# A change to a kernel

A Trainium2 kernel in raw Bass. Each change is traced through the code before it is run; then its result is given, and at the end why.

## The inputs

From the reference program:

~~~python
kernel_name = 'mk_seq_postln_d1_jaxref_r8_0b10b1'
~~~

The reference program's inputs, by name, type and shape:

~~~text
L0_attn_x: float32 [4, 1024, 128]
L0_attn_W_qkv: float32 [128, 3072]
L0_attn_W_f: float32 [64, 64]
L0_attn_b_f: float32 [64]
L0_attn_W_out: float32 [1024, 128]
L0_attn_b_out: float32 [128]
L0_ffn_W_exp: float32 [128, 512]
L0_ffn_b_exp: float32 [512]
L0_ffn_up_weights: float32 [9, 256, 2, 2]
L0_ffn_up_bias: float32 [512]
L0_ffn_down_weights: float32 [9, 256, 2, 2]
L0_ffn_W_con: float32 [512, 128]
L0_ffn_b_con: float32 [128]
L0_ffn_down_bias: float32 [128]
~~~

## The kernel

This version passes the check below. Parts that the changes do not touch are left out, as marked.

~~~python
import concourse.bass as bass
from concourse import mybir
from contextlib import ExitStack
def postln_linear_attention_butterfly_ffn_kernel(
    nc: bass.Bass,
    x: bass.AP,
    W_qkv: bass.AP,
    W_f: bass.AP,
    b_f: bass.AP,
    W_out: bass.AP,
    b_out: bass.AP,
    W_exp: bass.AP,
# ... lines 13 to 20 left out
):
# ... lines 22 to 25 left out
    BATCH, N, C = x.shape
    D = W_f.shape[0]
    HD = W_out.shape[0]
    HID = W_exp.shape[1]
    STAGES = up_weights.shape[0]
    PAIRS = HD // 128
    TILES = N // 128
    CH = 512
# ... lines 34 to 96 stand in the diff
        for use in order:
            ring_of[use] = len(ring_of)
    desk_of = {("wq",): 0, ("v", 0): 1, ("v", 1): 2, ("wcon",): 3}
    for s in range(SLOTS):
        order = []
# ... lines 102 to 119 left out
    xs_view = x.rearrange("b (t p) c -> b p t c", p=128)
    out_view = out.rearrange("b (h t p) c -> (b h) p t c", p=128, h=CHUNKS)
    ctx = ExitStack()
    with ctx:
        def sb(name, shape, dt=fp32):
            return ctx.enter_context(nc.sbuf_tensor(name, shape, dt))
        def pb(name):
            return ctx.enter_context(nc.psum_tensor(name, [128, CH], fp32))
        def sem(name):
            return ctx.enter_context(nc.semaphore(name))
        wq_h = sb("wq_h", [128, HD], fp32r)
        wq_l = sb("wq_l", [128, HD], fp32r)
        wk_h = sb("wk_h", [128, HD], fp32r)
        wk_l = sb("wk_l", [128, HD], fp32r)
# ... lines 134 to 145 left out
        part_b = sb("part_b", [128, 1])
# ... lines 147 to 157 left out
        ln_eps = sb("ln_eps", [128, 1])
        scratch = sb("scratch", [128, 1])
# ... lines 160 to 167 stand in the diff
        kx = sb("kx", [128, HD])
        ksum_cols = sb("ksum_cols", [128, PAIRS, 32])
        m_h = sb("m_h", [128, PAIRS, C], fp32r)
# ... lines 171 to 177 stand in the diff
        late = sb("late", [128, 2, CH])
        attnT, yT = late[:, 0, :], late[:, 1, :]
# ... lines 180 to 188 left out
        hid_l = sb("hid_l", [128, HT, CH], fp32r)
        y = sb("y", [128, 2, QUADS, C])
        y_up = sb("y_up", [128, HID])
        y_bias = sb("y_bias", [128, HT])
# ... lines 193 to 211 stand in the diff
        ring = [pb(f"ring{i}") for i in range(3)]
        spread_ps = pb("spread_ps")
        attn_ps = pb("attn_ps")
        kx_both = ctx.enter_context(nc.psum_tensor("kx_ps", [128, 2 * CH], fp32))
        kx_ps = [kx_both[:, 0:CH], kx_both[:, CH:2 * CH]]
        desk = pb("desk")
# ... lines 218 to 222 left out
        s_bf = sem("bf_loaded")
        s_bias = sem("biases_loaded")
# ... lines 225 to 231 stand in the diff
        s_cu = sem("coef_up_loaded")
        s_cd = sem("coef_dn_loaded")
        s_zero = sem("zeroed")
        s_wfz = sem("wf_zeroed")
        s_const = sem("constants_made")
# ... lines 237 to 251 left out
        s_xTh = sem("xT_hi")
        s_xTl = sem("first_xT_lo")
        s_made = sem("ring_bank_made")
# ... lines 255 to 262 stand in the diff
        s_r = sem("recip_done")
        s_rh = sem("recip_hi")
        s_rp = sem("recip_parts_done")
        s_rb = sem("recip_spread")
# ... lines 267 to 277 left out
        s_up = sem("up_butterfly")
        s_ub = sem("up_bias_butterfly")
        s_dn = sem("down_butterfly")
# ... lines 281 to 286 left out
        s_yo = sem("y_normalised")
        s_out = [sem(f"out_{i}_stored") for i in range(2)]
# ... lines 289 to 298 stand in the diff
            def column(dst, src):
                sp.dma_start(dst, src.rearrange("(p o) -> p o", o=1)).then_inc(s_bias, 16)
            def weights(part, done):
                cols = slice(part * HD, (part + 1) * HD)
                sp.dma_start(wqkv_raw[:, cols], W_qkv[:, cols]).then_inc(done, 16)
            for half in range(2):
                cols = slice(HD + half * CH, HD + (half + 1) * CH)
                sp.dma_start(wqkv_raw[:, cols], W_qkv[:, cols]).then_inc(s_wk[half], 16)
# ... lines 307 to 309 left out
            for h in range(2):
                sp.dma_start(bf_col[h * D:(h + 1) * D, :], b_f.rearrange("(p o) -> p o", o=1)).then_inc(s_bf, 16)
            weights(2, s_wv)
            sp.wait_ge(s_zero, 1)
            wo = W_out.rearrange("(a h e) c -> h e a c", h=2, e=D)
            for h in range(2):
                sp.dma_start(wout_diag[h * D:(h + 1) * D, :, h, :], wo[h, :, :, :]).then_inc(s_wout, 16)
            sp.dma_start(y_up[:, :], W_exp).then_inc(s_wffn, 16)
            for i in range(HT):
# ... lines 319 to 357 stand in the diff
            column(bdn_raw[:, :], down_bias)
# ... lines 359 to 371 stand in the diff
            for i in range(2):
                sp.wait_ge(s_out[i], 16 * (ALLCH // 2))
        @block.gpsimd
        def _(pool):
            g = nc.gpsimd
            g.memset(wf_diag[:, :], 0.0).then_inc(s_wfz, 1)
            g.memset(ident[:, :], 0.0).then_inc(s_const, 1)
            pool.wait_ge(s_const, 1)
# ... lines 380 to 386 left out
            g.memset(head_mask[:, :, :], 0.0).then_inc(s_const, 1)
            pool.wait_ge(s_const, 3)
            for part in range(2):
                for half in range(2):
                    rows = head_mask[half * D:(half + 1) * D, :, :]
                    g.affine_select(out=rows, in_=rows, compare_op=ALU.not_equal, fill=1.0,
# ... lines 393 to 401 stand in the diff
                    m = member[st][:, i, :].rearrange("p (hi b lo) -> p hi b lo", b=2, lo=1 << st)
                    g.affine_select(out=m, in_=m, compare_op=ALU.not_equal, fill=1.0, base=-(i << st),
# ... lines 404 to 429 stand in the diff
                                ALU.add).then_inc(s_ve[i], 1)
                pool.wait_ge(s_ve[i], n + 1)
                g.tensor_tensor(rstd[i][:, :], var_eps[i][:, :], minus_half[:, :].to_broadcast([128, QUADS]),
# ... lines 433 to 436 left out
            for s in range(SLOTS):
                if s == WEIGHTS_SLOT:
                    pool.wait_ge(s_wuh, 1)
# ... lines 440 to 448 stand in the diff
        def _(pe):
            t_ = nc.tensor
            def product(dst, pairs, start, stop):
# ... lines 452 to 454 left out
            def split(dst, lhs, rhs, start=True, stop=True):
                (lh, ll), (rh, rl) = lhs, rhs
                return product(dst, [(lh, rh), (lh, rl), (ll, rh)], start, stop)
# ... lines 458 to 464 left out
            def take_ring(use):
                if ring_of[use] >= 3:
                    pe.wait_ge(s_taken, ring_of[use] - 2)
# ... lines 468 to 483 left out
            def project_k(kt, half):
                b, t = kt // TILES, kt % TILES
                if half == 0 and t % QUADS == 0:
                    pe.wait_ge(s_xTh, CHUNKS * b + t // QUADS + 1)
                    if b:
                        pe.wait_ge(s_dtaken, desk_of["x", b, t // QUADS] + 1)
                    else:
                        pe.wait_ge(s_xTl, t // QUADS + 1)
                take_ring(("k", kt, half))
# ... lines 493 to 533 stand in the diff
                take_desk(("maps", b, half))
                pe.wait_ge(s_kxc, b + 1)
# ... lines 536 to 544 left out
                last.then_inc(s_dmade, 1)
            def spread(a):
                b, c, p = a // STEPS, a % STEPS // PAIRS, a % PAIRS
# ... lines 548 to 558 stand in the diff
                if c == 0 and p % (PAIRS // 2) == 0:
                    pe.wait_ge(s_dtaken, desk_of["maps", b, p // (PAIRS // 2)] + 1)
                if p == 0 and a:
                    pe.wait_ge(s_atc, a // PAIRS)
                pe.wait_ge(s_qnh, a + 1)
                pe.wait_ge(s_qnl, a + 1)
                split(attn_ps[:, :], (m_h[:, p, :], m_l[:, p, :]), (qn_h[:, a % NRING, :], qn_l[:, a % NRING, :]),
                      p == 0, p == PAIRS - 1).then_inc(s_at, 1)
# ... lines 567 to 582 left out
            def up_tile(f):
# ... lines 584 to 590 left out
                cols = slice(i * 128, (i + 1) * 128)
# ... lines 592 to 627 left out
            transpose_tiles(kx_ps[1], lambda i: xs[0][:, QUADS + i, :]).then_inc(s_xp, 1)
            transpose_weights(0, desk).then_inc(s_dmade, 1)
            transpose_weights(1, ring[2]).then_inc(s_wT, 1)
            pe.wait_ge(s_wh, 2)
# ... lines 632 to 649 stand in the diff
                    add_attn(a)
                for i in q_steps(s)[:1]:
# ... lines 652 to 673 stand in the diff
                    up_tile(f)
                if s in XT_SLOT:
                    transpose_x(*XT_SLOT[s])
                if s == 1:
# ... lines 678 to 684 stand in the diff
                if s == 3:
                    pe.wait_ge(s_wout, 32)
# ... lines 687 to 700 left out
        def _(act):
            a_ = nc.scalar
# ... lines 703 to 706 left out
            def hi(dst, src, done):
                a_.activation(dst, src, ACT.Copy).then_inc(done, 1)
            def k_relu(kt, half):
                act.wait_ge(s_made, ring_of["k", kt, half] + 1)
                if half == 0 and kt >= KRING:
                    act.wait_ge(s_kxt, 2 * (kt - KRING) + 2)
                    k_summed(act, (kt - KRING) // TILES, (kt - KRING) % TILES)
                a_.activation(k[kt % KRING][:, half * CH:(half + 1) * CH], bank(("k", kt, half))[:, :],
                              ACT.Relu).then_inc(s_taken, 1)
# ... lines 716 to 726 left out
            def kx_copy(b):
                act.wait_ge(s_kxt, 2 * TILES * (b + 1))
                if b:
                    act.wait_ge(s_dmade, desk_of["maps", b - 1, 1] + 1)
                a_.activation(kx[:, :], kx_both[:, :], ACT.Copy).then_inc(s_kxc, 1)
            def m_hi(b, half):
                act.wait_ge(s_dmade, desk_of["maps", b, half] + 1)
                if b:
                    act.wait_ge(s_at, STEPS * b - (PAIRS // 2 if half == 0 else 0))
                pairs = slice(half * (PAIRS // 2), (half + 1) * (PAIRS // 2))
# ... lines 737 to 748 stand in the diff
            def attn_copy(n):
                act.wait_ge(s_at, PAIRS * (n + 1))
                if n:
                    act.wait_ge(s_dmade, desk_of["attn", n - 1] + 1)
                a_.activation(attnT[:, :], attn_ps[:, :], ACT.Identity, bias=bout_col[:, :]).then_inc(s_atc, 1)
            def x1T_hi(n):
                act.wait_ge(s_dmade, desk_of["x1", n] + 1)
# ... lines 756 to 758 left out
            def gelu(f):
# ... lines 760 to 766 left out
                if i == 0 and n:
                    act.wait_ge(s_made, ring_of["down", n - 1] + 1)
                hi(hid_h[:, i, :], hid[:, f % 2, :], s_hh)
            def yT_copy(n):
                act.wait_ge(s_made, ring_of["down", n] + 1)
                if n:
                    act.wait_ge(s_dmade, desk_of["y", n - 1] + 1)
                a_.activation(yT[:, :], bank(("down", n))[:, :], ACT.Identity, bias=bdn_col[:, :]).then_inc(s_taken, 1)
# ... lines 775 to 781 stand in the diff
            act.wait_ge(s_bf, 48)
            act.wait_ge(s_bfz, 1)
            hi(bf_h[:, :], bf_row[:, :], s_bfh)
# ... lines 785 to 800 stand in the diff
                        hi(wq_h[:, half * CH:(half + 1) * CH], fold[:, :], s_wh)
                for a in spreads(s)[:1]:
# ... lines 803 to 821 stand in the diff
                    yT_copy(DOWN_SLOT[s])
                for f in UPS.get(s, []):
# ... lines 824 to 840 left out
                if s == WEIGHTS_SLOT:
                    act.wait_ge(s_up, 3 * STAGES)
                    hi(wup_h[:, :], y_up[:, :], s_wuh)
                    act.wait_ge(s_dmade, desk_of["wdn",] + 1)
# ... lines 845 to 848 left out
        def _(dve):
            v = nc.vector
# ... lines 851 to 872 stand in the diff
                    v.tensor_tensor(term_bias[:, 1, :], w[:, :, 1], desk[:, HT:2 * HT], ALU.mult).then_inc(s_dtaken, 1)
                    dve.wait_ge(s_dtaken, desk_of["bias", st] + 1)
                else:
                    dve.wait_ge(s_ub, 3 * st)
                    half = 1 << (st - LOCAL)
                    yb = y_bias[:, :].rearrange("p (hi i lo) -> p hi i lo", i=2, lo=half)
                    for i in range(2):
                        if half == 1:
                            v.tensor_tensor(term_bias[:, i, :].rearrange("p (hi b) -> p hi b", b=2),
                                            w[:, :, i].rearrange("p (hi b) -> p hi b", b=2),
                                            yb[:, :, i, :].to_broadcast([128, HT // 2, 2]), ALU.mult).then_inc(s_ub, 1)
                        else:
                            v.tensor_tensor(term_bias[:, i, :].rearrange("p (b lo) -> p b lo", b=2),
                                            w[:, :, i].rearrange("p (b lo) -> p b lo", b=2),
                                            yb[:, 0, i:i + 1, :].to_broadcast([128, 2, half]), ALU.mult).then_inc(s_ub, 1)
                dve.wait_ge(s_ub, 3 * st + (1 if st < LOCAL else 2))
                v.memset(scratch[:, :], 0.0)
                if st < LOCAL:
                    v.tensor_tensor(y_bias[:, :], term_bias[:, 0, :], term_bias[:, 1, :], ALU.add).then_inc(s_ub, 2)
                else:
                    v.tensor_tensor(y_bias[:, :], term_bias[:, 0, :], term_bias[:, 1, :], ALU.add).then_inc(s_ub, 1)
            def k_sum(kt):
                b, t = kt // TILES, kt % TILES
                dve.wait_ge(s_taken, ring_of["k", kt, 1] + 1)
                if t == 1:
# ... lines 898 to 925 stand in the diff
                lo(m_l[:, pairs, :].rearrange("p a c -> p (a c)"), desk[:, :],
                   m_h[:, pairs, :].rearrange("p a c -> p (a c)"), s_dtaken)
            def normalise_q(a):
                dve.wait_ge(s_rb, a + 1)
# ... lines 930 to 956 left out
            def residual(n):
                dve.wait_ge(s_dmade, desk_of["y", n] + 1)
                if n >= 2:
                    dve.wait_ge(s_out[n % 2], 16 * (n // 2))
                v.tensor_tensor(y[:, n % 2, :, :], desk[:, :].rearrange("p (t c) -> p t c", t=QUADS),
                                x1[:, n % X1BUF, :, :], ALU.add).then_inc(s_dtaken, 1)
                dve.wait_ge(s_dtaken, desk_of["y", n] + 1)
# ... lines 964 to 970 stand in the diff
            def hidden_lo(f):
                dve.wait_ge(s_hh, f + 1)
                lo(hid_l[:, f % HT, :], hid[:, f % 2, :], hid_h[:, f % HT, :], s_hl)
            v.memset(wout_diag, 0.0).then_inc(s_zero, 1)
# ... lines 975 to 981 stand in the diff
                lo(wk_l[:, cols], fold[:, :], wk_h[:, cols], s_wl)
            dve.wait_ge(s_bfh, 2)
            low_row = bf_rows[32:33, :].rearrange("p (h d) -> p h d", d=D)
            b_row, b_high = (r[32:33, :].rearrange("p (o d) -> p o d", o=1).to_broadcast([1, CH // D, D])
                             for r in (bf_row, bf_h.bitcast(fp32)))
            v.tensor_tensor(low_row, b_row, b_high, ALU.subtract).then_inc(s_bfl, 1)
# ... lines 988 to 1000 stand in the diff
                    ksum_mask(KSUM_SLOT[s])
                if s == 0:
                    for half, fold in enumerate([attn_ps, spread_ps]):
                        cols = slice(half * CH, (half + 1) * CH)
                        dve.wait_ge(s_wh, 3 + half)
# ... lines 1006 to 1014 stand in the diff
                    add_x(ATT_T_SLOT[s])
# ... lines 1016 to 1021 left out
                if s in ATT_T_SLOT:
# ... lines 1023 to 1030 stand in the diff
                    layer_norm_end(1, YT_SLOT[s], y[:, YT_SLOT[s] % 2, :, :], s_yo)
                if s in XT_SLOT:
                    xT_lo(*XT_SLOT[s])
                if s == 1:
# ... lines 1035 to 1041 stand in the diff
                    dve.wait_ge(s_fold, 6)
                    v.tensor_copy(vo[:, 4:8, :].rearrange("p a m -> p (a m)"), spread_ps[:, :]).then_inc(s_vod, 1)
                if s == 4:
                    dve.wait_ge(s_fold, 8)
                    v.tensor_copy(vo[:, 12:16, :].rearrange("p a m -> p (a m)"), spread_ps[:, :]).then_inc(s_vod, 1)
                    dve.wait_ge(s_const, 2)
                    v.reduce_sum(row_head[:, :], ident[:, :].rearrange("p (k i) -> p i k", i=16),
# ... lines 1049 to 1059 stand in the diff
                    v.tensor_tensor(bup_col[:, :], bup_raw[:, :], y_bias[:, :], ALU.add).then_inc(s_bc, 1)
                    dve.wait_ge(s_wdh, 1)
                    lo(wdn_l[:, :, :].rearrange("p a c -> p (a c)"), desk[:, :],
# ... lines 1063 to 1068 left out
def kernel(**inputs):
# ... lines 1070 to 1075 left out
    for name in _INS:
        a = _np.ascontiguousarray(inputs[name])
        arrays[f"in_{name}_dram"] = a
        args.append(nc.dram_tensor(f"in_{name}_dram", a.shape, _mybir.dt.from_np(a.dtype), kind="ExternalInput").ap())
    shape = inputs['L0_attn_x'].shape
    args.append(nc.dram_tensor("out_0_dram", shape, _mybir.dt.from_np(_np.dtype('float32')), kind="ExternalOutput").ap())
# ... lines 1082 to 1084 left out
~~~

## The check

Each version is built for the chip and then run in the instruction-level simulator with its race detector on. The run must end, and the outputs must be finite and agree with the reference within bounds. A version can fail by a data race, a semaphore race, a deadlock, NaN or inf, wrong values, a read of memory that it has not written, or a refusal by the build. The simulator fills memory that was never written with NaN and refuses most reads of bytes that still belong to an earlier tile. The race detector takes semaphore waits and drains, with what follows from them, as order. Queue order serves between TensorE's matmuls and transposes, except in the row-tile case below; on another engine it does not order a compute instruction's write after an earlier compute instruction's read, whatever the distance. It also counts as data races, when nothing orders them, two engines on one PSUM bank and 32-partition quadrant, reads included; two matmuls from different row tiles of one tiling mode into one bank and quadrant; and two Pool instructions in which different Q7 cores both read or both write the same 16 partitions, the cores being counted from each operand's start partition. A wait on an engine's compute instruction covers its earlier compute instructions. Most reads of SBUF or PSUM bytes last written under another tensor's name are refused, padding included.

## Change 1, to the kernel above

~~~diff
--- before.py
+++ after.py
@@ -34,63 +34,73 @@
     CHUNKS = N // CH
     STEPS = CHUNKS * PAIRS
     QUADS = CH // 128
-    QT = N // 4
+    QT = CH // 4
     HT = HID // 128
     ALLCH = BATCH * CHUNKS
     ALLT = BATCH * TILES
     NORM_EPS = 1e-6
     LN_EPS = 1e-5
-    SPREAD_AT = TILES + 2
+    FIRST = TILES // 2
+    SPREAD_AT = FIRST + PAIRS // 2 + 1
     ATTN_AT = SPREAD_AT + 1
-    K_DVE = BATCH
-    QRING = 22
+    QRING = 16
     KRING = 3
     NRING = 3
-    XBUF = 3
+    XBUF = 4
     X1BUF = 4
+    SLOTS = 47
+    def k_tiles(s):
+        if s < FIRST:
+            return [2 * s, 2 * s + 1]
+        return [s + FIRST] if s + FIRST < ALLT else []
+    def kx_tiles(s):
+        return [t for t in ([2 * s - 1, 2 * s] if s < FIRST else [s + FIRST - 1]) if 0 <= t < ALLT]
     def q_steps(s):
-        return [2 * (s - 1), 2 * (s - 1) + 1] if 1 <= s <= ALLT else []
-    def kx_tile(s):
-        return s - 1 if 1 <= s <= ALLT else None
+        a = 2 * (s - FIRST)
+        return [a, a + 1] if 0 <= a < BATCH * STEPS else []
     def spreads(s):
         a = 2 * (s - SPREAD_AT)
         return [a, a + 1] if 0 <= a < BATCH * STEPS else []
     def adds(s):
         a = 2 * (s - ATTN_AT)
         return [a, a + 1] if 0 <= a < BATCH * STEPS else []
-    KSUM_SLOT = {TILES * b + TILES + 1: b for b in range(BATCH)}
+    KSUM_SLOT = {TILES * b + FIRST + 1: b for b in range(BATCH)}
+    NORM_SLOT = {PAIRS // 2 * n + SPREAD_AT - 1: n for n in range(ALLCH)}
     MAPS_SLOT = {}
     for b in range(BATCH):
-        MAPS_SLOT[TILES * b + TILES + 1] = (b, 0)
-        MAPS_SLOT[TILES * b + TILES + 3] = (b, 1)
+        MAPS_SLOT[TILES * b + ATTN_AT - 2] = (b, 0)
+        MAPS_SLOT[TILES * b + ATTN_AT] = (b, 1)
     XT_SLOT = {}
     for b in range(1, BATCH):
-        XT_SLOT[TILES * b - 3] = (b, 0)
-        XT_SLOT[TILES * b + 2] = (b, 1)
+        XT_SLOT[TILES * (b - 1) + 2] = (b, 0)
+        XT_SLOT[TILES * (b - 1) + 5] = (b, 1)
     ATTN_LAST = [ATTN_AT + (PAIRS // 2) * (n + 1) - 1 for n in range(ALLCH)]
     ATT_T_SLOT = {ATTN_LAST[n] + 1: n for n in range(ALLCH)}
-    X1T_SLOT = {17: 0, 21: 1, 25: 2, 29: 3, 32: 4, 36: 5, 40: 6, 44: 7}
-    UPS = {18: [0], 19: [1], 20: [2], 21: [3], 22: [4], 23: [5], 24: [6], 25: [7],
-           26: [8], 27: [9], 28: [10], 29: [11], 30: [12], 31: [13], 32: [14, 15],
-           33: [16, 17], 34: [18, 19], 37: [20, 21], 38: [22, 23], 41: [24, 25], 42: [26, 27],
-           45: [28, 29, 30, 31]}
-    DOWN_SLOT = {22: 0, 26: 1, 30: 2, 33: 3, 35: 4, 39: 5, 43: 6, 46: 7}
-    YT_SLOT = {23: 0, 27: 1, 31: 2, 34: 3, 36: 4, 40: 5, 44: 6, 47: 7}
-    WEIGHTS_SLOT = 14
-    BIAS_SLOT = {4 + st: st for st in range(STAGES)}
+    X1T_SLOT = {ATTN_LAST[n] + 2: n for n in range(ALLCH)}
+    UPS = {}
+    DOWN_SLOT = {}
+    YT_SLOT = {}
+    for n in range(ALLCH):
+        per = [1, 1, 1, 1, 1, 1, 2, 4][n]
+        at = ATTN_LAST[n] + 3
+        for i in range(HT):
+            UPS.setdefault(at + i // per, []).append(HT * n + i)
+        DOWN_SLOT[at + HT // per] = n
+        YT_SLOT[at + HT // per + 1] = n
+    WEIGHTS_SLOT = 15
+    DOWN_STEP_SLOT = {5 + n: n for n in range(STAGES)}
+    BIAS_SLOT = {8 + st: st for st in range(7)}
     LOCAL = 7
-    SLOTS = 48
     ring_of = {}
     for s in range(SLOTS):
         order = []
-        if s < ALLT:
-            order.append(("k", s, 0))
+        order += [("k", kt, 0) for kt in k_tiles(s)[:1]]
+        if s in NORM_SLOT:
+            order.append(("norm", NORM_SLOT[s]))
         order += [("q", i) for i in q_steps(s)[:1]]
-        if s < ALLT:
-            order.append(("k", s, 1))
+        order += [("k", kt, 1) for kt in k_tiles(s)[:1]]
+        order += [("k", kt, half) for kt in k_tiles(s)[1:] for half in range(2)]
         order += [("q", i) for i in q_steps(s)[1:]]
-        if s in KSUM_SLOT:
-            order.append(("norm", KSUM_SLOT[s]))
         if s in DOWN_SLOT:
             order.append(("down", DOWN_SLOT[s]))
         order += [("up", f) for f in UPS.get(s, [])]
@@ -160,8 +170,8 @@
         warm = sb("warm", [128, 1])
         minus_half = sb("minus_half", [128, 1])
         xs = [sb(f"xs{i}", [128, TILES, C]) for i in range(XBUF)]
-        xT_h = sb("xT_h", [128, N], fp32r)
-        xT_l = sb("xT_l", [128, N], fp32r)
+        xT_h = sb("xT_h", [128, 2, N], fp32r)
+        xT_l = sb("xT_l", [128, 2, N], fp32r)
         q = sb("q", [128, QRING, CH])
         k = [sb(f"k{i}", [128, HD]) for i in range(KRING)]
         k_total = sb("k_total", [128, HD])
@@ -171,7 +181,7 @@
         m_l = sb("m_l", [128, PAIRS, C], fp32r)
         recip = sb("recip", [128, QT])
         recip_h = sb("recip_h", [128, QT], fp32r)
-        recip_parts = sb("recip_parts", [128, N], fp32r)
+        recip_parts = sb("recip_parts", [128, 2, CH], fp32r)
         qn = sb("qn", [128, 2, CH])
         qn_h = sb("qn_h", [128, NRING, CH], fp32r)
         qn_l = sb("qn_l", [128, NRING, CH], fp32r)
@@ -193,19 +203,17 @@
         term_bias = sb("term_bias", [128, 2, HT])
         coef_cols = sb("coef_cols", [128, STAGES, HT, 2])
         y_dn = sb("y_dn", [128, HID])
-        coef_scratch = nc.dram_tensor("coef_scratch", [2, STAGES, 2 * HID], fp32, kind="Internal").ap()
         cols_scratch = nc.dram_tensor("cols_scratch", [STAGES, HID, 2], fp32, kind="Internal").ap()
         q_flat = q[:, :, :].rearrange("p a n -> p (a n)")
-        STAGE = 6 * CH
-        wqkv_raw = q_flat[:, STAGE:STAGE + 3 * HD]
-        wT = q_flat[:, STAGE + 3 * HD:STAGE + 6 * HD]
-        wout_diag = q_flat[:, STAGE + 6 * HD:STAGE + 8 * HD].rearrange("p (a h c) -> p a h c", a=PAIRS, h=2)
+        wqkv_raw = q_flat[:, 0:3 * HD]
+        wT = q_flat[:, 3 * HD:6 * HD]
+        wout_diag = q_flat[:, 6 * HD:8 * HD].rearrange("p (a h c) -> p a h c", a=PAIRS, h=2)
         wcon_raw = qn[:, 0, :].rearrange("p (a c) -> p a c", a=HT)
         x1_flat = x1[:, :, :, :].rearrange("p r t c -> p (r t c)")
         coef_dn = x1_flat[:, 0:2 * HID]
         term_dn = [x1_flat[:, (2 + i) * HID:(3 + i) * HID] for i in range(2)]
         member = [late[:, :, :].rearrange("p r (a m) -> p (r a) m", m=128)[:, 2 * st:2 * st + 2, :] if st < 4 else
-                  xs[2][:, 2 * (st - 4):2 * (st - 4) + 2, :] for st in range(LOCAL)]
+                  xs[XBUF - 1][:, 2 * (st - 4):2 * (st - 4) + 2, :] for st in range(LOCAL)]
         coef_up = hid[:, :, :].rearrange("p r c -> p (r c)")
         y_flat = y[:, :, :, :].rearrange("p r t c -> p (r t c)")
         term_up = [y_flat[:, i * HID:(i + 1) * HID] for i in range(2)]
@@ -225,7 +233,6 @@
         s_xs = [sem(f"xs_{b}_loaded") for b in range(BATCH)]
         s_wffn = sem("ffn_weights_loaded")
         s_yb = sem("up_bias_loaded")
-        s_order = sem("coefs_reordered")
         s_cols = sem("coef_columns_reordered")
         s_ccol = sem("coef_columns_loaded")
         s_mem = sem("members_made")
@@ -255,8 +262,7 @@
         s_taken = sem("ring_bank_taken")
         s_dmade = sem("desk_made")
         s_dtaken = sem("desk_taken")
-        s_ksd = sem("k_summed_dve")
-        s_ksp = sem("k_summed_pool")
+        s_ks = sem("k_summed")
         s_kxt = sem("kx_half_added")
         s_kxc = sem("kx_copied")
         s_mh = sem("m_half_hi")
@@ -289,10 +295,7 @@
         def bank(use):
             return ring[ring_of[use] % 3]
         def k_summed(eng, b, t):
-            if b < K_DVE:
-                eng.wait_ge(s_ksd, b * (TILES - 1) + max(t, 1))
-            else:
-                eng.wait_ge(s_ksp, (b - K_DVE) * (TILES - 1) + max(t, 1))
+            eng.wait_ge(s_ks, b * (TILES - 1) + max(t, 1))
         block = ctx.enter_context(nc.Block())
         @block.sync
         def _(sp):
@@ -319,39 +322,23 @@
                 sp.dma_start(y_bias[:, i:i + 1], b_exp[i * 128:(i + 1) * 128].rearrange("(p o) -> p o", o=1))\
                     .then_inc(s_yb, 16)
             sp.dma_start(wcon_raw, W_con.rearrange("(a p) c -> p a c", p=128)).then_inc(s_wffn, 16)
-            def reorder(way, st):
-                w = [up_weights, down_weights][way][st, :, :, :]
-                src = w.rearrange("(hi lo) i j -> lo hi (i j)", lo=1 << st)
-                dst = coef_scratch[way, st, :].rearrange("(lo hi f) -> lo hi f", lo=1 << st, f=4)
-                sp.dma_start(dst, src).then_inc(s_order, 16)
             def load_up(n):
                 if n:
                     sp.wait_ge(s_up, 3 * n - 1)
-                row = coef_scratch[0, n, :].rearrange("(o n) -> o n", o=1)
+                row = up_weights[n, :, :, :].rearrange("(o k) i j -> o (k i j)", o=1)
                 sp.dma_start(coef_up, row.to_broadcast([128, 2 * HID])).then_inc(s_cu, 16)
             def load_down(n):
                 if n:
                     sp.wait_ge(s_dn, 3 * n - 1)
-                row = coef_scratch[1, STAGES - 1 - n, :].rearrange("(o n) -> o n", o=1)
+                row = down_weights[STAGES - 1 - n, :, :, :].rearrange("(o k) i j -> o (k i j)", o=1)
                 sp.dma_start(coef_dn, row.to_broadcast([128, 2 * HID])).then_inc(s_cd, 16)
-            def reorder_steps(first, end):
-                for n in range(first, end):
-                    reorder(0, n)
-                    reorder(1, STAGES - 1 - n)
-                sp.wait_ge(s_order, 32 * end)
-            reorder_steps(0, 1)
-            load_up(0)
-            load_down(0)
-            reorder_steps(1, STAGES)
-            for st in range(STAGES):
+            def reorder_columns(st):
                 src = up_weights[st, :, :, :].rearrange("(hi lo) i j -> hi i lo j", lo=1 << st)
                 dst = cols_scratch[st, :, :].rearrange("(hi i lo) j -> hi i lo j", i=2, lo=1 << st)
                 for i in range(2):
                     sp.dma_start(dst[:, i, :, :], src[:, i, :, :]).then_inc(s_cols, 16)
-            sp.wait_ge(s_cols, 32 * STAGES)
-            for st in range(STAGES):
-                sp.dma_start(coef_cols[:, st, :, :], cols_scratch[st, :, :].rearrange("(a p) j -> p a j", p=128))\
-                    .then_inc(s_ccol, 16)
+            load_up(0)
+            load_down(0)
             sp.dma_start(xs[1][:, :, :], xs_view[1, :, :, :]).then_inc(s_xs[1], 16)
             column(bout_col[:, :], b_out)
             column(bcon_col[:, :], b_con)
@@ -359,13 +346,20 @@
             for i in range(HT):
                 column(bup_raw[:, i:i + 1], up_bias[i * 128:(i + 1) * 128])
             for n in range(1, STAGES):
+                load_up(n)
                 load_down(n)
-                load_up(n)
-                if n == STAGES - 1:
-                    sp.wait_ge(s_ub, 3 * LOCAL)
+                if n < 4:
+                    for st in range(3 * (n - 1), 3 * n):
+                        reorder_columns(st)
+                if n == 3:
+                    sp.wait_ge(s_cols, 32 * STAGES)
+                    for st in range(STAGES):
+                        sp.dma_start(coef_cols[:, st, :, :], cols_scratch[st, :, :].rearrange("(a p) j -> p a j", p=128))\
+                            .then_inc(s_ccol, 16)
+                if n == 5:
                     sp.dma_start(xs[2][:, :, :], xs_view[2, :, :, :]).then_inc(s_xs[2], 16)
-            sp.wait_ge(s_dtaken, desk_of["attn", 1] + 1)
-            sp.dma_start(xs[0][:, :, :], xs_view[XBUF, :, :, :]).then_inc(s_xs[XBUF], 16)
+            sp.wait_ge(s_ub, 3 * LOCAL)
+            sp.dma_start(xs[3][:, :, :], xs_view[3, :, :, :]).then_inc(s_xs[3], 16)
             for n in range(ALLCH):
                 sp.wait_ge(s_yo, n + 1)
                 sp.dma_start(out_view[n, :, :, :], y[:, n % 2, :, :]).then_inc(s_out[n % 2], 16)
@@ -393,9 +387,9 @@
                                     base=-half - 16 * part, pattern=[[-2, PAIRS], [1, 32]],
                                     channel_multiplier=0).then_inc(s_const, 1)
                     pool.wait_ge(s_const, 4 + 2 * part + half)
-            g.memset(recip_parts[:, :].bitcast(fp32), 0.0).then_inc(s_const, 1)
+            g.memset(recip_parts[:, :, :].bitcast(fp32), 0.0).then_inc(s_const, 1)
             g.memset(late[:, :, :], 0.0).then_inc(s_mem, 1)
-            g.memset(xs[2][:, :, :], 0.0).then_inc(s_mem, 1)
+            g.memset(xs[XBUF - 1][:, :, :], 0.0).then_inc(s_mem, 1)
             pool.wait_ge(s_mem, 2)
             for st in range(LOCAL):
                 for i in range(2):
@@ -404,26 +398,18 @@
                                     pattern=[[-2 << st, 64 >> st], [0, 2], [-1, 1 << st]],
                                     channel_multiplier=1).then_inc(s_mem, 1)
             def up_step(n):
-                w = coef_up.rearrange("p (j i f) -> p i j f", i=2, f=2)
-                yv = y_up[:, :].rearrange("p (o j f) -> p o j f", o=1, f=2)
+                lo = 1 << n
+                w = coef_up.rearrange("p (hi lo j f) -> p hi j lo f", lo=lo, j=2, f=2)
+                yv = y_up[:, :].rearrange("p (hi f lo) -> p hi f lo", f=2, lo=lo)
                 pool.wait_ge(s_cu, 16 * (n + 1))
                 if n:
                     pool.wait_ge(s_up, 3 * n)
                 for f in range(2):
-                    g.tensor_tensor(term_up[f].rearrange("p (i j) -> p i j", i=2), w[:, :, :, f],
-                                    yv[:, :, :, f].to_broadcast([128, 2, HID // 2]), ALU.mult).then_inc(s_up, 1)
+                    g.tensor_tensor(term_up[f].rearrange("p (hi j lo) -> p hi j lo", j=2, lo=lo), w[:, :, :, :, f],
+                                    yv[:, :, f:f + 1, :].to_broadcast([128, HID // 2 // lo, 2, lo]),
+                                    ALU.mult).then_inc(s_up, 1)
                 pool.wait_ge(s_up, 3 * n + 2)
                 g.tensor_tensor(y_up[:, :], term_up[0], term_up[1], ALU.add).then_inc(s_up, 1)
-            def k_sum(kt):
-                b, t = kt // TILES, kt % TILES
-                pool.wait_ge(s_taken, ring_of["k", kt, 1] + 1)
-                if t == 1:
-                    pool.wait_ge(s_dmade, desk_of["ksum", b - 1] + 1)
-                    g.tensor_tensor(k_total[:, :], k[(kt - 1) % KRING][:, :], k[kt % KRING][:, :],
-                                    ALU.add).then_inc(s_ksp, 1)
-                else:
-                    k_summed(pool, b, t - 1)
-                    g.tensor_tensor(k_total[:, :], k_total[:, :], k[kt % KRING][:, :], ALU.add).then_inc(s_ksp, 1)
             def rstd_of(i, n):
                 pool.wait_ge(s_mv[i], QUADS * (n + 1))
                 g.tensor_tensor(var_eps[i][:, :], mean_var[i][:, :, 1], ln_eps[:, :].to_broadcast([128, QUADS]),
@@ -440,9 +426,6 @@
                     g.tensor_tensor(wup_l[:, :], y_up[:, :], wup_h[:, :].bitcast(fp32), ALU.subtract).then_inc(s_wul, 1)
                 if s in ATT_T_SLOT:
                     rstd_of(0, ATT_T_SLOT[s])
-                kt = kx_tile(s)
-                if kt is not None and kt // TILES >= K_DVE and kt % TILES:
-                    k_sum(kt)
                 if s in YT_SLOT:
                     rstd_of(1, YT_SLOT[s])
         @block.tensor
@@ -493,41 +476,44 @@
                 tok = slice(t * 128, (t + 1) * 128)
                 cols = slice(half * CH, (half + 1) * CH)
                 dst = bank(("k", kt, half))[:, :]
-                split(dst, (xT_h[:, tok], xT_l[:, tok]), (wk_h[:, cols], wk_l[:, cols]), stop=False)
+                split(dst, (xT_h[:, b % 2, tok], xT_l[:, b % 2, tok]), (wk_h[:, cols], wk_l[:, cols]), stop=False)
                 t_.matmul(dst, ones_r[:, :], bf_rows[:, :], start=False, stop=True).then_inc(s_made, 1)
             def project_q(i):
                 b, c, p = i // STEPS, i % STEPS // PAIRS, i % PAIRS
                 take_ring(("q", i))
                 cols = slice(c * CH, (c + 1) * CH)
                 split(bank(("q", i))[:, :], (wq_h[:, p * 128:(p + 1) * 128], wq_l[:, p * 128:(p + 1) * 128]),
-                      (xT_h[:, cols], xT_l[:, cols])).then_inc(s_made, 1)
+                      (xT_h[:, b % 2, cols], xT_l[:, b % 2, cols])).then_inc(s_made, 1)
             def add_kx(kt):
                 b, t = kt // TILES, kt % TILES
                 if t == 0:
                     pe.wait_ge(s_xs[b], 16)
                     if b:
                         pe.wait_ge(s_kxc, b)
+                    else:
+                        pe.wait_ge(s_xTl, 2)
                 pe.wait_ge(s_taken, ring_of["k", kt, 1] + 1)
                 for half in range(2):
                     t_.matmul(kx_ps[half], xs[b % XBUF][:, t, :], k[kt % KRING][:, half * CH:(half + 1) * CH],
                               start=t == 0, stop=t == TILES - 1).then_inc(s_kxt, 1)
             def ksum(b):
                 take_desk(("ksum", b))
+                if b == 0:
+                    pe.wait_ge(s_const, 3)
                 k_summed(pe, b, TILES - 1)
                 for p in range(PAIRS):
                     last = t_.matmul(desk[:, p:p + 1], k_total[:, p * 128:(p + 1) * 128], ones[:, :],
                                      start=True, stop=True)
                 last.then_inc(s_dmade, 1)
-            def norm(b):
-                take_ring(("norm", b))
-                pe.wait_ge(s_dtaken, desk_of["ksum", b] + 1)
-                pe.wait_ge(s_taken, ring_of["q", STEPS * b + STEPS - 1] + 1)
-                dst = bank(("norm", b))
+            def norm(n):
+                take_ring(("norm", n))
+                pe.wait_ge(s_dtaken, desk_of["ksum", n // CHUNKS] + 1)
+                pe.wait_ge(s_taken, ring_of["q", PAIRS * n + PAIRS - 1] + 1)
+                dst = bank(("norm", n))
                 for p in range(PAIRS):
                     for j in range(4):
-                        i = STEPS * b + (j // 2) * PAIRS + p
                         last = t_.matmul(dst[32 * j:32 * j + 32, 0:QT], ksum_cols[:, p, :],
-                                         q[:, i % QRING, (j % 2) * QT:(j % 2 + 1) * QT],
+                                         q[:, (PAIRS * n + p) % QRING, j * QT:(j + 1) * QT],
                                          start=p == 0, stop=p == PAIRS - 1)
                 last.then_inc(s_made, 1)
             def head_maps(b, half):
@@ -548,11 +534,11 @@
                 if a == 0:
                     pe.wait_ge(s_sel, 1)
                 if p == 0:
-                    pe.wait_ge(s_rp, 4 * b + 2 * c + 2)
+                    pe.wait_ge(s_rp, 4 * (CHUNKS * b + c + 1))
                 if a:
                     pe.wait_ge(s_qn, a)
                 sel = select[:, 2 * p:2 * p + 2, :].rearrange("p h m -> p (h m)")
-                t_.matmul(spread_ps[:, :], sel, recip_parts[:, c * CH:(c + 1) * CH],
+                t_.matmul(spread_ps[:, :], sel, recip_parts[:, c, :],
                           start=True, stop=True).then_inc(s_rb, 1)
             def add_attn(a):
                 b, c, p = a // STEPS, a % STEPS // PAIRS, a % PAIRS
@@ -632,18 +618,20 @@
             pe.wait_ge(s_wl, 2)
             pe.wait_ge(s_bfl, 1)
             for s in range(SLOTS):
-                if s < ALLT:
-                    project_k(s, 0)
+                for kt in k_tiles(s)[:1]:
+                    project_k(kt, 0)
                 if s == 0:
                     pe.wait_ge(s_dtaken, desk_of["wq",] + 1)
                     fold_wf(0, attn_ps)
                     pe.wait_ge(s_wTa, 2)
                     fold_wf(1, spread_ps)
-                if s == 1:
+                if s == FIRST:
                     pe.wait_ge(s_wh, 4)
                     pe.wait_ge(s_wl, 4)
                 if s in KSUM_SLOT:
                     ksum(KSUM_SLOT[s])
+                if s in NORM_SLOT:
+                    norm(NORM_SLOT[s])
                 for a in spreads(s)[:1]:
                     spread(a)
                 for a in adds(s)[:1]:
@@ -652,22 +640,25 @@
                     project_q(i)
                 if s in ATT_T_SLOT:
                     transpose_attn(ATT_T_SLOT[s])
-                if s < ALLT:
-                    project_k(s, 1)
+                for kt in k_tiles(s)[:1]:
+                    project_k(kt, 1)
                 for a in spreads(s)[1:]:
                     spread(a)
                 if s in YT_SLOT:
                     transpose_y(YT_SLOT[s])
                 for a in adds(s)[1:]:
                     add_attn(a)
+                for kt in kx_tiles(s)[:1]:
+                    add_kx(kt)
+                for kt in k_tiles(s)[1:]:
+                    project_k(kt, 0)
+                    project_k(kt, 1)
+                for kt in kx_tiles(s)[1:]:
+                    add_kx(kt)
                 for i in q_steps(s)[1:]:
                     project_q(i)
                 if s in MAPS_SLOT:
                     head_maps(*MAPS_SLOT[s])
-                if kx_tile(s) is not None:
-                    add_kx(kx_tile(s))
-                if s in KSUM_SLOT:
-                    norm(KSUM_SLOT[s])
                 if s in DOWN_SLOT:
                     down(DOWN_SLOT[s])
                 for f in UPS.get(s, []):
@@ -678,7 +669,7 @@
                     for grp in range(2):
                         take_desk(("v", grp))
                         transpose_weights(4 + grp, desk).then_inc(s_dmade, 1)
-                if s == 2:
+                if s == 1:
                     take_desk(("wcon",))
                     pe.wait_ge(s_wffn, 32)
                     transpose_tiles(desk, lambda i: wcon_raw[:, i, :]).then_inc(s_dmade, 1)
@@ -737,12 +728,14 @@
                 hi(m_h[:, pairs, :].rearrange("p a c -> p (a c)"), desk[:, :], s_mh)
             def xT_hi(b, c):
                 act.wait_ge(s_dmade, desk_of["x", b, c] + 1)
-                hi(xT_h[:, c * CH:(c + 1) * CH], desk[:, :], s_xTh)
-            def norm_eps(b):
-                act.wait_ge(s_made, ring_of["norm", b] + 1)
-                if b:
-                    act.wait_ge(s_rp, 4 * b)
-                a_.activation(recip[:, :], bank(("norm", b))[:, 0:QT], ACT.Copy, bias=NORM_EPS).then_inc(s_taken, 1)
+                if b > 1:
+                    act.wait_ge(s_made, ring_of["q", STEPS * (b - 2) + PAIRS * (c + 1) - 1] + 1)
+                hi(xT_h[:, b % 2, c * CH:(c + 1) * CH], desk[:, :], s_xTh)
+            def norm_eps(n):
+                act.wait_ge(s_made, ring_of["norm", n] + 1)
+                if n:
+                    act.wait_ge(s_rp, 4 * n)
+                a_.activation(recip[:, :], bank(("norm", n))[:, 0:QT], ACT.Copy, bias=NORM_EPS).then_inc(s_taken, 1)
             def recip_hi(b):
                 act.wait_ge(s_r, b + 1)
                 hi(recip_h[:, :], recip[:, :], s_rh)
@@ -775,7 +768,7 @@
             act.wait_ge(s_wT, 1)
             a_.activation(wT[:, 2 * CH:3 * CH], ring[0][:, :], ACT.Copy).then_inc(s_wTa, 1)
             act.wait_ge(s_xp, 1)
-            hi(xT_h[:, 0:CH], kx_ps[0], s_xTh)
+            hi(xT_h[:, 0, 0:CH], kx_ps[0], s_xTh)
             for half, fold in enumerate([attn_ps, spread_ps]):
                 act.wait_ge(s_fold, half + 1)
                 hi(wk_h[:, half * CH:(half + 1) * CH], fold[:, :], s_wh)
@@ -785,16 +778,18 @@
             hi(bf_rows[0:1, :].rearrange("p (h d) -> p h d", d=D),
                bf_row[0:1, :].rearrange("p (o d) -> p o d", o=1).to_broadcast([1, CH // D, D]), s_bfh)
             act.wait_ge(s_xp, 2)
-            hi(xT_h[:, CH:2 * CH], kx_ps[1], s_xTh)
+            hi(xT_h[:, 0, CH:2 * CH], kx_ps[1], s_xTh)
             act.wait_ge(s_wT, 3)
             a_.activation(wT[:, CH:2 * CH], ring[2][:, :], ACT.Copy).then_inc(s_wTa, 1)
             for s in range(SLOTS):
-                if s - 1 in KSUM_SLOT:
-                    recip_hi(KSUM_SLOT[s - 1])
+                if s - 1 in NORM_SLOT:
+                    recip_hi(NORM_SLOT[s - 1])
                 if s in KSUM_SLOT:
                     kx_copy(KSUM_SLOT[s])
-                if s < ALLT:
-                    k_relu(s, 0)
+                for kt in k_tiles(s)[:1]:
+                    k_relu(kt, 0)
+                if s in NORM_SLOT:
+                    norm_eps(NORM_SLOT[s])
                 if s == 0:
                     for half, fold in enumerate([attn_ps, spread_ps]):
                         act.wait_ge(s_fold, half + 3)
@@ -803,19 +798,20 @@
                     qn_hi(a)
                 for i in q_steps(s)[:1]:
                     q_relu(i)
-                if s < ALLT:
-                    k_relu(s, 1)
+                for kt in k_tiles(s)[:1]:
+                    k_relu(kt, 1)
                 for a in spreads(s)[1:]:
                     qn_hi(a)
                 for n in range(ALLCH):
                     if ATTN_LAST[n] == s:
                         attn_copy(n)
+                for kt in k_tiles(s)[1:]:
+                    k_relu(kt, 0)
+                    k_relu(kt, 1)
                 for i in q_steps(s)[1:]:
                     q_relu(i)
                 if s in MAPS_SLOT:
                     m_hi(*MAPS_SLOT[s])
-                if s in KSUM_SLOT:
-                    norm_eps(KSUM_SLOT[s])
                 if s in DOWN_SLOT:
                     if s == min(DOWN_SLOT):
                         act.wait_ge(s_bc, 2)
@@ -851,22 +847,23 @@
             def lo(dst, src, high, done):
                 v.tensor_tensor(dst, src, high.bitcast(fp32), ALU.subtract).then_inc(done, 1)
             def down_step(n):
-                w = coef_dn.rearrange("p (j i f) -> p i j f", i=2, f=2)
-                yv = y_dn[:, :].rearrange("p (i j o) -> p i j o", i=2, o=1)
+                lo = 1 << (STAGES - 1 - n)
+                w = coef_dn.rearrange("p (hi lo j f) -> p hi j f lo", lo=lo, j=2, f=2)
+                yv = y_dn[:, :].rearrange("p (hi j lo) -> p hi j lo", j=2, lo=lo)
                 dve.wait_ge(s_cd, 16 * (n + 1))
                 if n:
                     dve.wait_ge(s_dn, 3 * n)
                 else:
                     dve.wait_ge(s_dtaken, desk_of["wcon",] + 1)
-                for i in range(2):
-                    v.tensor_tensor(term_dn[i].rearrange("p (j f) -> p j f", f=2), w[:, i, :, :],
-                                    yv[:, i, :, :].to_broadcast([128, HID // 2, 2]), ALU.mult).then_inc(s_dn, 1)
+                for j in range(2):
+                    v.tensor_tensor(term_dn[j].rearrange("p (hi f lo) -> p hi f lo", f=2, lo=lo), w[:, :, j, :, :],
+                                    yv[:, :, j:j + 1, :].to_broadcast([128, HID // 2 // lo, 2, lo]),
+                                    ALU.mult).then_inc(s_dn, 1)
                 dve.wait_ge(s_dn, 3 * n + 2)
                 v.tensor_tensor(y_dn[:, :], term_dn[0], term_dn[1], ALU.add).then_inc(s_dn, 1)
             def bias_step(st):
                 w = coef_cols[:, st, :, :]
-                if st == 0:
-                    dve.wait_ge(s_ccol, 16 * STAGES)
+                dve.wait_ge(s_ccol, 16 * (st + 1))
                 if st < LOCAL:
                     dve.wait_ge(s_dmade, desk_of["bias", st] + 1)
                     v.tensor_tensor(term_bias[:, 0, :], w[:, :, 0], desk[:, 0:HT], ALU.mult).then_inc(s_ub, 1)
@@ -898,28 +895,29 @@
                     if b:
                         dve.wait_ge(s_dmade, desk_of["ksum", b - 1] + 1)
                     v.tensor_tensor(k_total[:, :], k[(kt - 1) % KRING][:, :], k[kt % KRING][:, :],
-                                    ALU.add).then_inc(s_ksd, 1)
+                                    ALU.add).then_inc(s_ks, 1)
                 else:
                     k_summed(dve, b, t - 1)
-                    v.tensor_tensor(k_total[:, :], k_total[:, :], k[kt % KRING][:, :], ALU.add).then_inc(s_ksd, 1)
+                    v.tensor_tensor(k_total[:, :], k_total[:, :], k[kt % KRING][:, :], ALU.add).then_inc(s_ks, 1)
             def ksum_mask(b):
                 dve.wait_ge(s_dmade, desk_of["ksum", b] + 1)
                 if b:
-                    dve.wait_ge(s_made, ring_of["norm", b - 1] + 1)
+                    dve.wait_ge(s_made, ring_of["norm", CHUNKS * b - 1] + 1)
                 v.tensor_tensor(ksum_cols[:, :, :], head_mask[:, :, :],
                                 desk[:, 0:PAIRS].rearrange("p (a o) -> p a o", o=1).to_broadcast([128, PAIRS, 32]),
                                 ALU.mult).then_inc(s_dtaken, 1)
-            def reciprocal(b):
-                dve.wait_ge(s_taken, ring_of["norm", b] + 1)
+            def reciprocal(n):
+                dve.wait_ge(s_taken, ring_of["norm", n] + 1)
                 v.reciprocal(recip[:, :], recip[:, :]).then_inc(s_r, 1)
-            def recip_split(b):
-                dve.wait_ge(s_rh, b + 1)
+            def recip_split(n):
+                dve.wait_ge(s_rh, n + 1)
+                if n >= CHUNKS:
+                    dve.wait_ge(s_rb, PAIRS * (n - 1))
                 for j in range(4):
-                    if b and j % 2 == 0:
-                        dve.wait_ge(s_rb, STEPS * (b - 1) + PAIRS * (j // 2 + 1))
                     rows = slice(32 * j, 32 * j + 32)
-                    v.scalar_tensor_tensor(recip_parts[rows, j * QT:(j + 1) * QT], recip_h[rows, :].bitcast(fp32),
-                                           part_b[rows, :], recip[rows, :], ALU.mult, ALU.add).then_inc(s_rp, 1)
+                    v.scalar_tensor_tensor(recip_parts[rows, n % CHUNKS, j * QT:(j + 1) * QT],
+                                           recip_h[rows, :].bitcast(fp32), part_b[rows, :], recip[rows, :],
+                                           ALU.mult, ALU.add).then_inc(s_rp, 1)
             def m_lo(b, half):
                 dve.wait_ge(s_mh, 2 * b + half + 1)
                 pairs = slice(half * (PAIRS // 2), (half + 1) * (PAIRS // 2))
@@ -964,7 +962,7 @@
                 layer_norm(1, n, y[:, n % 2, :, :])
             def xT_lo(b, c):
                 dve.wait_ge(s_xTh, CHUNKS * b + c + 1)
-                lo(xT_l[:, c * CH:(c + 1) * CH], desk[:, :], xT_h[:, c * CH:(c + 1) * CH], s_dtaken)
+                lo(xT_l[:, b % 2, c * CH:(c + 1) * CH], desk[:, :], xT_h[:, b % 2, c * CH:(c + 1) * CH], s_dtaken)
             def x1T_lo(n):
                 dve.wait_ge(s_x1h, n + 1)
                 lo(x1T_l[:, :], desk[:, :], x1T_h[:, :], s_dtaken)
@@ -975,7 +973,7 @@
             dve.wait_ge(s_wT, 2)
             v.tensor_copy(wT[:, 3 * CH:4 * CH], ring[1][:, :]).then_inc(s_wTd, 1)
             dve.wait_ge(s_xTh, 1)
-            lo(xT_l[:, 0:CH], kx_ps[0], xT_h[:, 0:CH], s_xTl)
+            lo(xT_l[:, 0, 0:CH], kx_ps[0], xT_h[:, 0, 0:CH], s_xTl)
             for half, fold in enumerate([attn_ps, spread_ps]):
                 cols = slice(half * CH, (half + 1) * CH)
                 dve.wait_ge(s_wh, half + 1)
@@ -988,13 +986,13 @@
             dve.wait_ge(s_dmade, desk_of["wq",] + 1)
             v.tensor_copy(wT[:, 0:CH], desk[:, :]).then_inc(s_dtaken, 1)
             dve.wait_ge(s_xTh, 2)
-            lo(xT_l[:, CH:2 * CH], kx_ps[1], xT_h[:, CH:2 * CH], s_xTl)
+            lo(xT_l[:, 0, CH:2 * CH], kx_ps[1], xT_h[:, 0, CH:2 * CH], s_xTl)
             for s in range(SLOTS):
-                if s - 1 in KSUM_SLOT:
-                    if s - 1 == min(KSUM_SLOT):
+                if s - 1 in NORM_SLOT:
+                    if s - 1 == min(NORM_SLOT):
                         dve.wait_ge(s_part, 1)
                         dve.wait_ge(s_const, 8)
-                    recip_split(KSUM_SLOT[s - 1])
+                    recip_split(NORM_SLOT[s - 1])
                 if s in KSUM_SLOT:
                     if s == min(KSUM_SLOT):
                         dve.wait_ge(s_const, 7)
@@ -1006,9 +1004,11 @@
                         lo(wq_l[:, cols], fold[:, :], wq_h[:, cols], s_wl)
                 for a in spreads(s)[:1]:
                     normalise_q(a)
-                kt = kx_tile(s)
-                if kt is not None and kt // TILES < K_DVE and kt % TILES:
-                    k_sum(kt)
+                if s in NORM_SLOT:
+                    reciprocal(NORM_SLOT[s])
+                for kt in kx_tiles(s):
+                    if kt % TILES:
+                        k_sum(kt)
                 for a in spreads(s)[:1]:
                     qn_lo(a)
                 if s in ATT_T_SLOT:
@@ -1023,8 +1023,6 @@
                     layer_norm_end(0, ATT_T_SLOT[s], x1[:, ATT_T_SLOT[s] % X1BUF, :, :], s_x1)
                 if s in MAPS_SLOT:
                     m_lo(*MAPS_SLOT[s])
-                if s in KSUM_SLOT:
-                    reciprocal(KSUM_SLOT[s])
                 for f in UPS.get(s, []):
                     hidden_lo(f)
                 if s in YT_SLOT:
@@ -1035,7 +1033,7 @@
                     for grp in range(2):
                         dve.wait_ge(s_dmade, desk_of["v", grp] + 1)
                         v.tensor_copy(wT[:, (4 + grp) * CH:(5 + grp) * CH], desk[:, :]).then_inc(s_dtaken, 1)
-                if s == 2:
+                if s == 1:
                     dve.wait_ge(s_dmade, desk_of["wcon",] + 1)
                     v.tensor_copy(y_dn[:, :], desk[:, :]).then_inc(s_dtaken, 1)
                 if s == 3:
@@ -1049,11 +1047,13 @@
                                  axis=mybir.AxisListType.X).then_inc(s_row, 1)
                     part_cols = ident[:, :].rearrange("p (k b i) -> p b k i", b=2, i=16)[:, 1, :, :]
                     v.reduce_sum(row_part[:, :], part_cols, axis=mybir.AxisListType.XY).then_inc(s_row, 1)
-                if 2 <= s < 2 + STAGES:
-                    down_step(s - 2)
+                if s in DOWN_STEP_SLOT:
+                    down_step(DOWN_STEP_SLOT[s])
                 if s in BIAS_SLOT:
                     bias_step(BIAS_SLOT[s])
                 if s == WEIGHTS_SLOT:
+                    for st in range(LOCAL, STAGES):
+                        bias_step(st)
                     dve.wait_ge(s_bias, 16 * (3 + HT))
                     v.tensor_tensor(bdn_col[:, :], bcon_col[:, :], bdn_raw[:, :], ALU.add).then_inc(s_bc, 1)
                     dve.wait_ge(s_ub, 3 * STAGES)
~~~

### Trace

1. Hunks in order.
- Constants: QT 256 to 128, QRING 16, XBUF 4, SLOTS 47, new `k_tiles`, `kx_tiles` and `NORM_SLOT`, regenerated slot maps, new ring order.
- Buffers: `xT_h`/`xT_l` doubled, `recip` halved, `recip_parts` [128,2,CH], staging from offset 0 of `q_flat`, `member` in `xs[3]`, `coef_scratch` removed.
- Semaphores: `s_order` removed, `s_ksd`/`s_ksp` merged into `s_ks`.
- SP: coefficients read straight from the weights, column reorder moved into the step loop, `xs` loads moved.
- Pool: `up_step` rewritten, `k_sum` removed.
- PE, ACT: double tiles in slots 0 to 3, norm per chunk, the `s_wh`/`s_wl` waits moved to slot FIRST, wcon moved to slot 1.
- DVE: `down_step` rewritten, `bias_step` wait changed, `recip_split` reshaped, down steps at slots 5 to 13, bias steps at 8 to 14 with the last two at 15.

2. Numbers. Eight `ALLCH` entries with CHUNKS = 2 give BATCH 4, N 1024, TILES 8, PAIRS 8, STEPS 16, HID 512, HT 4, STAGES 9. Then FIRST 4, SPREAD_AT 9, ATTN_AT 10. Norm slots are 4n+8, ksum slots 8b+5. The last YT slot is 44+1+1 = 46, inside SLOTS 47.

3. Space. `q` loses 6*2 KiB, `xs` gains 4 KiB, `xT` gains 8 KiB, `recip` and `recip_h` lose 0.5 KiB each. The sum falls by 1 KiB. Staging ends at 8*HD = 8192 = 16*512, the exact end of `q`.

4. Can q overwrite staging still in use? Step 0 comes at slot 4, steps 6 to 11 (over `wT`) at slots 7 to 9, steps 12 to 15 (over `wout_diag`) at 10 and 11. DVE takes the last vo fold at slot 4 (`dve.wait_ge(s_fold, 8)`). For steps 6 to 15, `q_relu` follows a PE product issued after those folds; PE completes matmuls in order.

5. Did moving `pe.wait_ge(s_wh, 4)` and `s_wl` to slot 4 uncover `attn_ps` for the vo folds around slot 3? DVE takes ("v",0) in slot 1 after its slot 0 `lo` reads, and those waited on `s_wh` 3 and 4. PE's wcon transpose in slot 1 takes the desk after the v copies. The lines of `take_desk` are left out; if it waits for the previous taking, the reads are covered.

6. Early k tiles. Slot 0 fills ring banks 0, 1, 2 with k(0,0), k(0,1), k(1,0); `pe.wait_ge(s_wTa, 2)` precedes the last. Slot 1: `k_relu(3,0)` needs `s_kxt` 2 (tile 0, slot 0) and `s_ks` 1 (tile 1, the first sum in slot 1). Slot 3: tile 7 needs kx 4, from slot 2. Slot 6: tile 10 needs kx 7, from slot 4. The ring order k0, norm, q, k1, second tile, q matches PE and ACT. No cycle appears.

7. kx banks. `add_kx(0)` now waits `s_xTl` 2, which covers DVE's reads and, through `s_xTh`, ACT's. `add_kx(8)` at slot 5 waits `s_kxc` 1, issued at the head of ACT's slot 5 after kx 7 from slot 4. This holds.

8. xT halves. (2,0) at slot 10 waits for q step 7, from slot 7; (2,1) at slot 13 waits for q 15, from slot 11. The k products on the old half precede on PE. `xT_l` is ordered through `s_xTh`.

9. Norm chain. `norm(0)` at slot 8 needs q 7 from slot 7. `norm_eps`, `reciprocal`, `recip_hi`, `recip_split` then run through slots 8 and 9; the first spread waits `s_rp` 4. Chunk n>=2 waits `s_rb` 8(n-1), the end of chunk n-2's spreads. Rows 32j take columns 128j and the rest stays zero from Pool, so each spread sums the intended row.

10. Butterflies. Up: `(hi lo j f)` holds k = hi*lo+lo', j the output and f the input; lo = 1<<n matches the `(hi i lo)` layout of `cols_scratch`. At n=8 the shape is [128,1,2,256], at n=0 [128,256,2,1]. Down sums over j into f with lo = 1<<(8-n), the old transpose in natural order. Three free dims fit the three-dim operands of `tensor_tensor`. The values agree.

11. SP progress. `load_down(3)` waits `s_dn` 8, from down step 2 in slot 7. All 18 reorders are awaited together by `sp.wait_ge(s_cols, 32 * STAGES)`. `xs[2]` follows down step 4 (slot 9) and is wanted at slot 10. `xs[3]` waits `s_ub` 21 (slot 14) and is wanted at slot 18. No deadlock shows.

12. Column loads. At n == 3 SP issues nine DMAs back to back, each `.then_inc(s_ccol, 16)`, with nothing between them. The old consumer waited once for `16 * STAGES` = 144, a total that only all nine can reach. The new line is `dve.wait_ge(s_ccol, 16 * (st + 1))`: 16 at st 0, 32 at st 1, up to 144 at st 8. Can another DMA's increments meet the 16? The Trainium skill's DMA page says a transfer's engines finish independently, each posting +1, that DMAs sharing a semaphore in flight can fill one another's count, and that completion is not FIFO per issuing engine. So 16 may be ten from stage 0 and six from stage 1.

13. Does anything else order stage 0's load before its first use? At slot 8 DVE runs `down_step(3)`, waiting `s_cd` 64; that load was issued before the column loads. `load_down(4)` comes after them on SP, but DVE does not wait for it before `bias_step(0)`. The desk wait concerns PE only. At st 0 all nine loads can be in flight. `w[:, :, 0]` can therefore read `coef_cols[:, 0]` before its DMA landed. Only st 8 has a full total.

14. Other shared DMA counts. `s_cu` and `s_cd` have one load in flight, each next one gated by `s_up` or `s_dn`. The printed waits on `s_wffn` and `s_wout` use totals of 32. Only `s_ccol` has partial waits.

15. Slot 15 now holds both x1(0) and wdn on the desk. The lines that set their order on PE and in `desk_of` are left out, so this stays open.

16. Weighing. The certain fault is the partial wait on `s_ccol`, present on every schedule as a wait that different DMAs' increments can meet. The unordered read of `coef_cols` is its consequence and ranks second. The rest traces clean. The forecast is a semaphore race at `bias_step(0)`, with the data race on `coef_cols` the alternative report.

Verdict before the run: it fails with a semaphore race (chance of passing: 10 in 100).

### Result

The version failed with a semaphore race.

~~~text
SemaphoreRace: DVE (I-3515) waits for semaphore $115 coef_columns_loaded >= 16, which can be met by SP (I-110) (incremented it to 16) and also by SP (I-115) (incremented it to 96): on hardware the wait may pass after either.
~~~

## Trying a fix

Step 12 found it: DVE's I-3515 is stage 0's wait for 16 on `coef_columns_loaded`; SP's I-110 raises the count to 16 and I-115 to 96, the sixth of nine loads in flight. The wait needs the full 144, as before the change.

~~~diff
--- before.py
+++ after.py
@@ -864,5 +864,5 @@
             def bias_step(st):
                 w = coef_cols[:, st, :, :]
-                dve.wait_ge(s_ccol, 16 * (st + 1))
+                dve.wait_ge(s_ccol, 16 * STAGES)
                 if st < LOCAL:
                     dve.wait_ge(s_dmade, desk_of["bias", st] + 1)
~~~

Only all nine column loads together reach 144, so every read of `coef_cols` follows every load. SP issues them at `n == 3`, after down step 2 in slot 7 and before `load_up(4)`, so the wait in slot 8 closes no cycle. Space and other counts stay unchanged. The repeated wait at later stages is already met. The remaining risk is a second fault in left-out lines, such as the desk order of slot 15. Chance of passing: 77 in 100.

The patched version passed the check.

The run confirms the count of 144: the patched version passed the check, though it was not run on a chip. The patch cures the fault, since stage 0 now waits for all nine loads and the later stages follow it on DVE. It gives up the change's start of a stage on its own load. Repeating the wait at later stages adds nothing. The slot 15 desk order, named as a risk, raised no report.

## Why change 1 failed

The rule that decides the case: a wait for at least a count must not be one that an increment it does not count can help to meet. Such an increment is safe when it is ordered after the wait, or after the increments that the wait counts. Here the later column loads were ordered after neither. The check's message shows it, since the wait for 16 can be met by SP's I-110 and also by I-115, and the DMA page of the Trainium skill gives the reason that step 12 cites. Before the change, one wait at stage 0 for `16 * STAGES` protected the reads. A run on a chip could read stale bytes too: the page reports stale reads on trn2 from such shared counts. This kernel was not run on a chip.

The trace in hindsight. The forecast was right. Steps 12 and 13 decided it.

At least one step is false. Step 14 says "Only `s_ccol` has partial waits", but `dve.wait_ge(s_out[n % 2], 16 * (n // 2))` is partial too, as are the `s_cu` and `s_cd` waits at `16 * (n + 1)`. Those are gated, the first because SP waits `s_yo` before each store.

Steps 5 and 15 rested on left-out lines. The patched version differs from the failing one only in the wait and passed, so the check found no fault in either place; step 15's slot 15 order stands there unchanged.

To carry over. When a change replaces one wait for the total of several DMAs on a shared semaphore by growing partial waits, check whether those DMAs can be in flight together. If they can, a partial count does not name which one has landed.
